# A change to a kernel

A Trainium2 kernel in raw Bass. Each change is traced through the code before it is run; then its result is given, and at the end why.

## The inputs

From the reference program:

~~~python
kernel_name = 'mk_adaln_d2_jaxref_r8_8f2392'
~~~

The reference program's inputs, by name, type and shape:

~~~text
L0_attn_hidden_states: float32 [1, 2048, 128]
L0_attn_Wq: float32 [128, 128]
L0_attn_bq: float32 [128]
L0_attn_Wk: float32 [128, 128]
L0_attn_bk: float32 [128]
L0_attn_Wv: float32 [128, 128]
L0_attn_bv: float32 [128]
L0_attn_Wo: float32 [128, 128]
L0_attn_bo: float32 [128]
L0_ffn_Wg: float32 [128, 8]
L0_ffn_bg: float32 [8]
L0_ffn_W1: float32 [8, 128, 512]
L0_ffn_b1: float32 [8, 512]
L0_ffn_W2: float32 [8, 512, 128]
L0_ffn_b2: float32 [8, 128]
L0_c: float32 [1, 128]
L0_wmod: float32 [128, 768]
L1_attn_slope_rate: float32 [8, 1, 1]
L1_attn_qkvu_w: float32 [512, 128]
L1_attn_qkvu_b: float32 [512]
L1_attn_out_w: float32 [128, 128]
L1_attn_out_b: float32 [128]
L1_attn_theta: float32 [8, 1, 16]
L1_ffn_router_W: float32 [128, 15]
L1_ffn_router_b: float32 [15]
L1_ffn_sW1: float32 [128, 128]
L1_ffn_sb1: float32 [128]
L1_ffn_sW2: float32 [128, 128]
L1_ffn_sb2: float32 [128]
L1_ffn_eW1: float32 [15, 128, 128]
L1_ffn_eb1: float32 [15, 128]
L1_ffn_eW2: float32 [15, 128, 128]
L1_ffn_eb2: float32 [15, 128]
L1_c: float32 [1, 128]
L1_wmod: float32 [128, 768]
~~~

## The kernel

This version passes the check below. Parts that the changes do not touch are left out, as marked.

~~~python
from contextlib import ExitStack
import numpy as np
import concourse.bass as bass
from concourse import mybir
F32 = mybir.dt.float32
I32 = mybir.dt.int32
ALU = mybir.AluOpType
ACT = mybir.ActivationFunctionType
AX = mybir.AxisListType
P = 128
C = 128
T = 2048
J = T // P
NS = P // 2
NG = NS // 4
TOPK = int(3 * np.log(T))
EPS_LN = 1e-5
NEG = -3.0e38
E0, H0 = 8, 512
HC = H0 // P
NB0 = T // P + E0 - 1
HEADS, HD = 8, 16
E1, TOP1 = 15, 3
EPS_RMS = 1e-6
TWO_PI = [6.28125, float(np.float32(np.round((2 * np.pi - 6.28125) * 2**20) / 2**20))]
TWO_PI.append(float(np.float32(2 * np.pi - TWO_PI[0] - TWO_PI[1])))
INV_2PI = float(np.float32(0.5 / np.pi))
ROUND = 1.5 * 2.0**23
PI_IN = 3.1415925
class Chain:
    def __init__(self, eng, sem):
        self.eng, self.sem, self.n = eng, sem, 0
    def note(self, ins):
        self.n += 1
        ins.then_inc(self.sem, 1)
        return self.n
    def wait(self, n):
        self.eng.wait_ge(self.sem, n)
    def __call__(self, ins):
        self.wait(self.note(ins))
def shape_constants():
# ... lines 42 to 68 left out
    ident = np.eye(P)
    before = np.triu(np.ones((P, P)), 1)
# ... lines 71 to 74 left out
    phase = np.tile(np.repeat([[np.pi / 2, 0.25], [0, 0]], HD, axis=0), (4, 1))
    last = np.tile(8.0 - np.arange(8), (P, 1))
    steps = np.tile(128.0 * np.arange(J), (P, 1))
    pidx = np.arange(P, dtype=float)[:, None]
    eidx = np.tile(np.arange(E0, dtype=float), (P, 1))
# ... lines 80 to 92 left out
TABLE, COLS = shape_constants()
NFIRST = COLS["dft"][0] + P
ROW_C0, ROW_C1, ROW_SB1, ROW_EB1 = 0, 1, 2, 3
ROW_QB = ROW_EB1 + E1
ROW_KB = ROW_QB + 2
ROW_TH = ROW_KB + 2
ROW_UB = ROW_TH + 2
NROWS = ROW_UB + 1
def build(nc, a, out):
    ctx = ExitStack()
    with ctx:
        def sb(name, shape, dt=F32):
            return ctx.enter_context(nc.sbuf_tensor(name, shape, dt))
        def sem(name):
            return ctx.enter_context(nc.semaphore(name))
        tab = sb("tab", [P, TABLE.shape[1]])
        def tb(name):
            at, (r, w) = COLS[name]
            return tab[0:r, at:at + w]
        ident, dft, idft, before, prev = (tb(n) for n in ("ident", "dft", "idft", "before", "prev"))
# ... lines 113 to 117 left out
        ones = sb("ones", [P, P])
        modc = sb("modc", [P, 2, 4])
        gate = sb("gate", [P, 2, 2, C])
        space_d = sb("space_d", [P, T])
        gsign, gneg, gmag = (space_d[:, 512 * k:512 * k + 512].rearrange("p (l k c) -> p l k c", l=2, k=2) for k in range(3))
        x = sb("x", [P, J, C])
        z = sb("z", [P, J, C])
        stats = sb("stats", [P, J, 6])
        mv = sb("mv", [P, J, 2])
        var_eps = sb("var_eps", [P, J])
        std = sb("std", [P, J])
        rstd = sb("rstd", [P, J])
        nmr = sb("nmr", [P, J])
# ... lines 131 to 192 left out
        slot = sb("slot", [P, J], I32)
        past = sb("past", [P, E0])
        bexp = sb("bexp", [P, 1])
        bexp_c = sb("bexp_c", [P, 1])
        bhot = sb("bhot", [P, E0])
        bhotT = sb("bhotT", [E0, P])
        bexpT = sb("bexpT", [1, P], I32)
        b1all = sb("b1all", [P, P, HC])
        zero = sb("zero", [P, C])
        w1b = space_c[:, 0:4 * H0].rearrange("p (s n) -> p s n", s=4)
        w2b = space_c[:, 4 * H0:8 * H0].rearrange("p (s k n) -> p s k n", s=4, k=HC)
        b2rows = sb("b2rows", [E0, C])
        bsel = sb("bsel", [E0, 2, P])
        xb = sb("xb", [P, 4, C])
        xTb = sb("xTb", [P, 2, P])
        b1b = sb("b1b", [P, 2, HC])
        hb = space_d[:, 0:2 * H0].rearrange("p (u n) -> p u n", u=2)
        yb = sb("yb", [P, 4, C])
        yg = z
        xsort = nc.dram_tensor("xsort", (NB0 * P, C), F32).ap()
        ysort = nc.dram_tensor("ysort", (NB0 * P, C), F32).ap()
        def block_of(it, v, back):
            c = 3 + v - back
            return 4 * it + c, c % 4, it + c // 4
        def wait_if(eng, s, value):
            if not isinstance(value, int) or value > 0:
                eng.wait_ge(s, value)
# ... lines 220 to 227 left out
        decay = sb("decay", [P, HEADS])
        decay_v = sb("decay_v", [P, HEADS, HD])
        decay_h = sb("decay_h", [P, 2, C // 2])
        total_s = sb("total_s", [P, 2, C // 2])
        cmask = wmod[:, :, :].rearrange("p l n -> p (l n)")[:, 0:HEADS * P].rearrange("p (h n) -> p h n", h=HEADS)
        space_e = sb("space_e", [P, 2 * T])
        trig = space_e[:, :].rearrange("p (g t) -> p g t", g=2)
        qk = space_a[:, :].rearrange("p (w g t) -> p w g t", w=2, g=2)
        hT3 = hT
        act4 = space_d[:, :].rearrange("p (n c) -> p n c", n=4)
        vpad = space_e[:, 0:J * 4 * 3 * HD].rearrange("p (m q a d) -> p m q a d", m=J, q=4, a=3)
        kt = space_b[:, :].rearrange("p (m g c) -> p m g c", m=J, g=2)
        run = space_c[:, 0:(J + 1) * C].rearrange("p (m g c) -> p m g c", m=J + 1, g=2)
# ... lines 241 to 243 left out
        sc = space_d[:, :].rearrange("p (u g h n) -> p u g h n", u=2, g=2, h=4)
        msq = sb("msq", [P, J])
        rms = sb("rms", [P, J])
        irms = sb("irms", [P, J])
        ssr = space_c[0:1, 0:T]
        ssq = sb("ssq", [P, J])
        uT = z[:, :, :].rearrange("p j c -> p (j c)")
        oT = hTf
        oT2 = space_b[:, 0:T]
        yT = space_b[:, T:2 * T].rearrange("c (p j) -> c p j", j=J)
        turns = state[:, :, :, :].rearrange("p m g c -> p (m g c)")
        part = space_q[:, :]
        pos = turns.bitcast(I32)
# ... lines 257 to 284 left out
        def expert_of(it, v, back):
            c = 2 + v - back
            return 2 * it + c, c % 2, it + c // 2
        ps = ctx.enter_context(nc.psum_tensor("ps", [P, 8, 512], F32))
# ... lines 289 to 292 left out
         oh_up, oh_ok, attn_up, x_ok, wo_ok, xb_ok, st_out) = (sem(n) for n in """ld_x_0 ld_x_1 got_0 got_1 got_2 got_3 ld_tab ld_tab2 ld_rows
         ld_mod ld_att fill_ok dve_seq pool_seq cols_up cols_ok silu_ok mod_up modc_ok
         gate_ok var_ok std_ok nmr_ok zV_ok zA_ok hT_up hT_ok hT_all q_ok k_ok prod_up prod_ok v0_up v0_ok lagf_up
         lagf_ok lag_up lag_ok candd_ok call_up cnt_ok cnt_up g_ok gprev_up gx_ok gh_up gh_ok toep_up
         gb_ok aT_up aT_ok oh_up oh_ok attn_up x_ok wo_ok xb_ok st_out""".split())
        (ld_moe, pool_zero, score_up, choice_ok, count_up, slot_ok, bexp_ok, bexp_up,
         bhotT_ok, b1all_up, b1all_ok, zfill, scattered, xT_up, xT_ok, b1_ok, h_up, hA_ok, hV_ok, y_up,
         y_ok, ld_w1_0, ld_w1_1, ld_w1_2, ld_w1_3, ld_w2_0, ld_w2_1, ld_w2_2, ld_w2_3, ld_xb_0, ld_xb_1, ld_xb_2, ld_xb_3,
         st_y_0, st_y_1, st_y_2, st_y_3) = (sem(n) for n in """
         ld_moe pool_zero score_up choice_ok count_up slot_ok bexp_ok bexp_up bhotT_ok
         b1all_up b1all_ok zfill scattered xT_up xT_ok b1_ok h_up hA_ok hV_ok y_up y_ok
         ld_w1_0 ld_w1_1 ld_w1_2 ld_w1_3 ld_w2_0 ld_w2_1 ld_w2_2 ld_w2_3 ld_xb_0 ld_xb_1 ld_xb_2 ld_xb_3 st_y_0 st_y_1 st_y_2 st_y_3""".split())
        (ld_l1w, ld_l1b, ld_rows2, ld_r, wT_up, wT_ok, ang_ok, angP_ok, angV_ok, trig_ok, decay_ok0, decay_ok,
         qk_up, act4_ok, qkV_ok, qkP_ok, u_up, u_ok, v_up, v_ok, vz_ok, kt_up, ktA_ok,
         ktV_ok, st_up, run_ok, total_ok, state_ok, cmask_ok, qz_ok, qdA_ok, qdP_ok, sc_up, sc_ok,
         o_up, oT_ok, oT2_ok, ssr_up, ssr_ok, ssq_in, msq_ok, rms_ok, yT_ok, logit_up,
         ldiff_ok, lexp_ok, cw_ok, cwT_up, cwT_ok, b2g_ok, base_up, eu_up, hid_ok, edb_up, accb_ok, ew2g_ok,
# ... lines 310 to 316 left out
        ld_x, got = (ld_x_0, ld_x_1), (got_0, got_1, got_2, got_3)
        ld_e, ld_e2 = (ld_e_0, ld_e_1), (ld_e2_0, ld_e2_1)
        ld_w1, ld_w2 = (ld_w1_0, ld_w1_1, ld_w1_2, ld_w1_3), (ld_w2_0, ld_w2_1, ld_w2_2, ld_w2_3)
        ld_xb, st_y = (ld_xb_0, ld_xb_1, ld_xb_2, ld_xb_3), (st_y_0, st_y_1, st_y_2, st_y_3)
        LN_V = (2, 2, 2, 3)
        def z_ready(eng, n, b):
            eng.wait_ge(zV_ok, sum(LN_V) * (n - 1) + sum(LN_V[:b + 1]))
            eng.wait_ge(zA_ok, (J - sum(LN_V)) * (n - 1) + 4 * (b + 1) - sum(LN_V[:b + 1]))
        phase = tb("phase")
        def whole_turns_off(eng, seq, g, fused):
            ang = trig[:, g, :]
            seq(eng.tensor_scalar(turns, part, ROUND, ROUND, ALU.add, ALU.subtract))
            for piece in TWO_PI:
                if fused:
                    ins = eng.scalar_tensor_tensor(out=ang, in0=turns, scalar=-piece, in1=ang, op0=ALU.mult, op1=ALU.add)
                else:
                    seq(eng.tensor_scalar(part, turns, piece, None, ALU.mult))
                    ins = eng.tensor_tensor(ang, ang, part, ALU.subtract)
                if piece != TWO_PI[-1]:
                    seq(ins)
            return ins
        psq = ps[:, 0:4, :].rearrange("p b (g m) -> p m (b g)", m=P)
        pst = ps[:, 3, :].rearrange("p (m b) -> p m b", m=8)
        def take_prod(copy, i, q):
            return copy(prod[32 * q:32 * q + 32, :, i::4], psq[32 * i:32 * i + 32, 32 * i + q:32 * i + 32:4, :])
        gbv = gb[:, :, :].rearrange("p g (i m q) -> p i q m g", i=4, q=4)
        def take_toep(copy, i, q):
            return copy(gbv[32 * i:32 * i + 32, i, q, :, :], pst[32 * q:32 * q + 32, :, i::4])
        @block.sync
        def _(eng):
# ... lines 347 to 363 left out
                    dst = rows[at:at + 2, :].rearrange("g (h s d) -> g h s d", h=4, s=2)[:, :, half, :]
                    eng.dma_start(dst, s3).then_inc(ld_rows2, 16)
            eng.dma_start(wg[:, :], a["L0_ffn_Wg"]).then_inc(ld_moe, 16)
            eng.dma_start(bg_b[:, :], a["L0_ffn_bg"].partition_broadcast(P)).then_inc(ld_moe, 16)
            eng.dma_start(b1rows[:, :], a["L0_ffn_b1"]).then_inc(ld_moe, 16)
            eng.dma_start(b2rows[:, :], a["L0_ffn_b2"]).then_inc(ld_moe, 16)
            eng.wait_ge(pool_zero, 1)
            eng.dma_start(xsort.rearrange("(b p) c -> p b c", p=P), zero[:, None, :].to_broadcast([P, NB0, C])).then_inc(zfill, 16)
            eng.dma_start(v_b[:, :], a["L1_attn_qkvu_b"][2 * C:3 * C].partition_broadcast(P)).then_inc(ld_l1b, 16)
            eng.dma_start(ob_b[:, :], a["L1_attn_out_b"].partition_broadcast(P)).then_inc(ld_l1b, 16)
            eng.dma_start(slope[:, :], a["L1_attn_slope_rate"].rearrange("h a b -> (h a b)").partition_broadcast(P)).then_inc(ld_l1b, 16)
            eng.dma_start(rw[:, :], a["L1_ffn_router_W"]).then_inc(ld_r, 16)
            eng.dma_start(rb_b[:, :], a["L1_ffn_router_b"].partition_broadcast(P)).then_inc(ld_r, 16)
            eng.dma_start(b2r[1:E1 + 1, :], a["L1_ffn_eb2"]).then_inc(ld_r, 16)
            eng.dma_start(b2r[0:1, :], a["L1_ffn_sb2"].rearrange("(a c) -> a c", a=1)).then_inc(ld_r, 16)
            def expert_id(b):
                return eng.value_load(bexpT[0:1, bass.ds(b, 1)], min_val=0, max_val=E0 - 1)
            def load_w1(b, slot_, rnd):
                e = expert_id(b)
                wait_if(eng, h_up, b - 3)
                eng.dma_start(w1b[:, slot_, :], a["L0_ffn_W1"][bass.ds(e, 1)].rearrange("e p n -> (e p) n")).then_inc(ld_w1[slot_], 16)
                return e
            def load_w2(b, slot_, rnd, e):
                wait_if(eng, y_up, b - 3)
                eng.dma_start(w2b[:, slot_, :, :], a["L0_ffn_W2"][bass.ds(e, 1)].rearrange("e (k p) n -> p (e k) n", p=P)).then_inc(ld_w2[slot_], 16)
            def step(it, v, e, last=False):
                if e is None:
                    e = expert_id(block_of(it, v, -1)[0])
                e2 = None
                if not last or v < 2:
                    e2 = load_w1(*block_of(it, v, -2))
                if not last or v < 3:
                    load_w2(*block_of(it, v, -1), e)
                return e2
            def round_of(it, last=False):
                e = None
                for v in range(4):
                    e = step(it, v, e, last)
# ... lines 402 to 404 left out
                load_w2(*block_of(0, b - 3, 0), e)
            load_w1(*block_of(0, 1, 0))
            round_of(0)
            with eng.Fori(1, (NB0 - 3) // 4 - 1) as it:
                round_of(it)
            round_of((NB0 - 3) // 4 - 1, last=True)
            def load_e(e, u, rnd):
                shared = isinstance(e, int) and e == 0
                wait_if(eng, ew2g_ok, e - 1)
                eng.dma_start(ew2[:, u, :], a["L1_ffn_sW2"] if shared else
                              a["L1_ffn_eW2"][bass.ds(e - 1, 1)].rearrange("e p n -> (e p) n")).then_inc(ld_e2[u], 16)
                wait_if(eng, eu_up, 4 * e - 4)
                eng.dma_start(ew1[:, u, :], a["L1_ffn_sW1"] if shared else
                              a["L1_ffn_eW1"][bass.ds(e - 1, 1)].rearrange("e p n -> (e p) n")).then_inc(ld_e[u], 16)
            for v in (-2, -1):
                load_e(*expert_of(0, v, 0))
# ... lines 421 to 432 left out
        def _(eng):
# ... lines 434 to 444 left out
            def layer_norm(n, spread, lag=2):
                for b in range(4 + lag):
                    if b < 4:
                        eng.wait_ge(var_ok, 4 * (n - 1) + b + 1)
                        eng.activation(std[:, 4 * b:4 * b + 4], var_eps[:, 4 * b:4 * b + 4], ACT.Sqrt).then_inc(std_ok, 1)
                    if 1 <= b < 5:
                        eng.wait_ge(nmr_ok, 4 * (n - 1) + b)
                        for j in range(4 * b - 4 + LN_V[b - 1], 4 * b):
                            eng.activation(z[:, j, :], x[:, j, :], ACT.Identity, bias=nmr[:, j:j + 1], scale=rstd[:, j:j + 1]).then_inc(zA_ok, 1)
                    if b >= lag:
                        eng.wait_ge(hT_up, 4 * (n - 1) + b - lag + 1)
                        spread(b - lag).then_inc(hT_ok, 1)
            def scaled(b):
                eng.wait_ge(modc_ok, 1)
                return eng.activation(hT[:, :, 4 * b:4 * b + 4], ps[:, b, :].rearrange("c (j m) -> c m j", m=P), ACT.Copy, scale=modc[:, 0, 1:2])
# ... lines 460 to 478 left out
                                       ACT.Copy).then_inc(wT_ok, 1)
            eng.activation(wvu[:, :], ps[:, 4, 2 * C:4 * C], ACT.Copy).then_inc(wT_ok, 1)
            eng.activation(wo1_g[:, :], ps[:, 5, 0:C], ACT.Copy).then_inc(wT_ok, 1)
            eng.wait_ge(ld_tab2, 16)
            eng.wait_ge(fill_ok, 7)
            eng.wait_ge(cols_ok, 1)
            for g in range(2):
                eng.activation(trig[:, g, :], pos, ACT.Copy, scale=cols[:, ROW_TH + g:ROW_TH + g + 1]).then_inc(ang_ok, 1)
            eng.wait_ge(ang_ok, 2)
            eng.activation(part, trig[:, 1, :], ACT.Identity, bias=phase[:, 1:2], scale=INV_2PI).then_inc(ang_ok, 1)
            eng.wait_ge(toep_up, 1)
            eng.wait_ge(fill_ok, 3)
            for i in range(4):
# ... lines 492 to 503 left out
            for g in (1, 0):
                eng.wait_ge(angV_ok, 2 - g)
                eng.activation(trig[:, g, :], trig[:, g, :], ACT.Sin).then_inc(trig_ok, 1)
            def relu_a(b, slot_, rnd):
                u = slot_ % 2
                wait_if(eng, h_up, b + 1)
                wait_if(eng, b1_ok, b + 1)
                wait_if(eng, y_up, b - 1)
                for k in range(2):
                    r = eng.activation(hb[:, u, k * P:k * P + P], ps[:, 2 + u, k * P:k * P + P], ACT.Relu, bias=b1b[:, u, k:k + 1])
                r.then_inc(hA_ok, 1)
            def load_x(b, slot_, rnd):
                wait_if(eng, xT_up, b - 3)
                eng.dma_start(xb[:, slot_, :], xsort.rearrange("(b p) c -> b p c", p=P)[bass.ds(b, 1)].rearrange("b p c -> (b p) c")).then_inc(ld_xb[slot_], 16)
            def store_y(b, slot_, rnd):
                wait_if(eng, y_ok, b + 1)
                eng.dma_start(ysort.rearrange("(b p) c -> b p c", p=P)[bass.ds(b, 1)].rearrange("b p c -> (b p) c"), yb[:, slot_, :]).then_inc(st_y[slot_], 16)
            eng.wait_ge(scattered, J * 16)
            for b in range(4):
                load_x(*block_of(0, b - 3, 0))
            for v in range(-2, 0):
                relu_a(*block_of(0, v, 1))
            load_x(*block_of(0, 1, 0))
            def round_of(it, last=False):
                for v in range(4):
                    store_y(*block_of(it, v, 3))
                    if not last or v < 2:
                        load_x(*block_of(it, v, -2))
                    relu_a(*block_of(it, v, 1))
            round_of(0)
            with eng.Fori(1, (NB0 - 3) // 4 - 1) as it:
                round_of(it)
            round_of((NB0 - 3) // 4 - 1, last=True)
            relu_a(*block_of(0, NB0 - 3, 1))
            for b in range(NB0 - 3, NB0):
                store_y(*block_of(0, b - 3, 0))
            eng.wait_ge(ld_l1b, 48)
            eng.activation(decay[:, :], slope[:, :], ACT.Exp).then_inc(decay_ok0, 1)
            layer_norm(3, lambda b: eng.activation(hT3[:, :, 4 * b:4 * b + 4], ps[:, b, :].rearrange("c (j p) -> c p j", p=P), ACT.Identity,
                                                   bias=modc[:, 1, 0:1], scale=modc[:, 1, 1:2]))
            for n in range(16):
                w, g, b = 1 - n // 8, n // 4 % 2, n % 4
# ... lines 546 to 552 left out
            for b in range(4):
                eng.wait_ge(u_up, b + 1)
                eng.activation(uT[:, 512 * b:512 * b + 512], ps[:, b, :], ACT.Identity, bias=cols[:, ROW_UB:ROW_UB + 1]).then_inc(u_ok, 1)
            for n in range(0, 8, 2):
                eng.wait_ge(kt_up, n + 1)
# ... lines 558 to 560 left out
            eng.wait_ge(qkP_ok, 4)
            def row_of(b):
                eng.wait_ge(state_ok, 2)
                eng.wait_ge(ssr_up, b + 1)
                eng.activation(ssr[0:1, 512 * b:512 * b + 512], ps[0:1, 6 + b % 2, :], ACT.Copy).then_inc(ssr_ok, 1)
            for m in range(J + 2):
# ... lines 567 to 571 left out
                    r.then_inc(qdA_ok, 1)
                if m % 4 == 1 and m > 4:
                    b = m // 4 - 1
                    eng.wait_ge(o_up, 4 * b + 4)
                    eng.activation(oT[:, 512 * b:512 * b + 512], ps[:, 4 + b % 2, :], ACT.Copy).then_inc(oT_ok, 1)
                    eng.activation(oT2[:, 512 * b:512 * b + 512], ps[:, 4 + b % 2, :], ACT.Square).then_inc(oT2_ok, 1)
                if m % 4 == 3 and m > 4:
                    row_of(m // 4 - 1)
            row_of(3)
            eng.wait_ge(msq_ok, 1)
            eng.activation(rms[:, :], msq[:, :], ACT.Sqrt).then_inc(rms_ok, 1)
            layer_norm(4, lambda b: eng.activation(h4T[:, 512 * b:512 * b + 512], ps[:, b, :], ACT.Identity, bias=modc[:, 1, 2:3],
                                                   scale=modc[:, 1, 3:4]))
            eng.wait_ge(ldiff_ok, 1)
            eng.activation(lexp[:, :, :], ldiff[:, :, :], ACT.Exp).then_inc(lexp_ok, 1)
            def relu_e(e, u, rnd):
                eng.activation(ebs[:, u:u + 1], cols[:, bass.ds(e + ROW_SB1, 1)], ACT.Copy).then_inc(ebs_ok, 1)
                eng.wait_ge(ebs_ok, e + 1)
                for b in range(4):
                    eng.wait_ge(eu_up, 4 * e + b + 1)
                    if b == 0:
                        wait_if(eng, edb_up, 4 * e - 4)
                    eng.activation(hid[:, u, 512 * b:512 * b + 512], ps[:, b, :], ACT.Relu, bias=ebs[:, u:u + 1]).then_inc(hid_ok, 1)
# ... lines 595 to 597 left out
                for v in range(2):
                    relu_e(*expert_of(it, v, 0))
        @block.gpsimd
        def _(eng):
            seq = Chain(eng, pool_seq)
            eng.memset(ones[:, :], 1.0).then_inc(fill_ok, 1)
            eng.memset(zero[:, :], 0.0).then_inc(pool_zero, 1)
            eng.memset(ind[:, :], 0.0).then_inc(fill_ok, 1)
            eng.memset(gb[:, :, :], 0.0).then_inc(fill_ok, 1)
            eng.wait_ge(fill_ok, 3)
            eng.memset(ind[:, 0:J], float(P)).then_inc(fill_ok, 1)
            eng.memset(restart[:, :, :], 1.0).then_inc(fill_ok, 1)
            eng.wait_ge(fill_ok, 5)
            eng.memset(restart[:, :, 0:1], 0.0).then_inc(fill_ok, 1)
            eng.iota(pos, pattern=[[1, T]], base=0, channel_multiplier=0).then_inc(fill_ok, 1)
            eng.wait_ge(gate_ok, 1)
            eng.wait_ge(ld_att, 8 * 16)
            eng.tensor_tensor(wo_g[:, :], wqkvo[:, 3, :], gate[:, 0, 0, :], ALU.mult).then_inc(wo_ok, 1)
            seq(eng.tensor_tensor(bo_g[:, :], bo_b[:, :], gate[:, 0, 0, :], ALU.mult))
            z_ready(eng, 1, 3)
            eng.tensor_tensor(x[:, :, :], x[:, :, :], bo_g[:, None, :].to_broadcast([P, J, C]), ALU.add).then_inc(xb_ok, 1)
            eng.wait_ge(ang_ok, 3)
            whole_turns_off(eng, seq, 1, fused=False).then_inc(angP_ok, 1)
            eng.wait_ge(slot_ok, 1)
            eng.wait_ge(zfill, 16)
            for j in range(J):
                eng.indirect_dma_start(out=xsort, out_offset=bass.IndirectOffsetOnAxis(ap=slot[:, j:j + 1], axis=0),
                                       in_=z[:, j, :], in_offset=None).then_inc(scattered, 16)
            eng.wait_ge(wT_ok, 10)
            eng.tensor_tensor(wo1_g[:, :], wo1_g[:, :], gate[:, 1, 0, :], ALU.mult).then_inc(wo_ok, 1)
            for k in range(4):
                eng.wait_ge(st_y[k], 16 * ((NB0 - 1 - k) // 4 + 1))
            for j in range(J):
                eng.indirect_dma_start(out=yg[:, j, :], out_offset=None, in_=ysort,
                                       in_offset=bass.IndirectOffsetOnAxis(ap=slot[:, j:j + 1], axis=0)).then_inc(got[j // 4], 16)
            seq(eng.tensor_tensor(ob_g[:, :], ob_b[:, :], gate[:, 1, 0, :], ALU.mult))
            eng.wait_ge(angV_ok, 2)
            eng.memset(qd[:, :, :, :, :], 0.0).then_inc(qz_ok, 1)
            eng.wait_ge(decay_ok, 1)
            eng.tensor_tensor(cmask[:, :, :], tb("causal")[:, None, :].to_broadcast([P, HEADS, P]),
                              decay_v[:, :, 0:1].to_broadcast([P, HEADS, P]), ALU.mult).then_inc(cmask_ok, 1)
            eng.wait_ge(trig_ok, 2)
            for n in range(3, 16, 4):
# ... lines 641 to 646 left out
            def spread_q(m):
                if m >= 2:
                    eng.wait_ge(sc_up, m - 1)
                for h in range(2, 4):
                    eng.tensor_copy(qd[32 * h:32 * h + 32, m % 2, :, h, :], qk[32 * h:32 * h + 32, 0, :, m * P:m * P + P]).then_inc(qdP_ok, 1)
                    eng.wait_ge(qdP_ok, 2 * m + h - 1)
# ... lines 653 to 659 left out
            def gate_w(e, u, rnd):
                wait_if(eng, ld_e2[u], 16 * (rnd + 1))
                wait_if(eng, edb_up, 4 * e - 4)
                eng.tensor_tensor(ew2g[:, u, :], ew2[:, u, :], gate[:, 1, 1, :], ALU.mult).then_inc(ew2g_ok, 1)
# ... lines 664 to 666 left out
        def _(eng):
# ... lines 668 to 767 left out
            def normalised(n, b):
                z_ready(eng, n, b)
                for j in range(4 * b, 4 * b + 4):
                    mm = eng.transpose(ps[:, b, (j % 4) * P:(j % 4 + 1) * P], z[:, j, :], ident)
                mm.then_inc(hT_up, 1)
# ... lines 773 to 787 left out
            eng.wait_ge(bexp_ok, 1)
            eng.transpose(ps[0:1, 0, 0:P], bexp_c[:, :], ident)
            eng.transpose(ps[0:E0, 1, 0:P], bhot[:, :], ident).then_inc(bexp_up, 1)
            eng.wait_ge(bhotT_ok, 1)
            for k in range(HC):
                mm = eng.matmul(ps[:, 7, k * P:k * P + P], b1rows[:, k * P:k * P + P], bhotT[:, :], start=True, stop=True)
            mm.then_inc(b1all_up, 1)
            def turn(b, slot_, rnd):
                u = slot_ % 2
                wait_if(eng, ld_xb[slot_], 16 * (rnd + 1))
                wait_if(eng, xT_ok, b - 1)
                eng.transpose(ps[:, u, 0:P], xb[:, slot_, :], ident).then_inc(xT_up, 1)
            def up(b, slot_, rnd):
                u = slot_ % 2
                wait_if(eng, xT_ok, b + 1)
                wait_if(eng, hA_ok, b - 1)
                wait_if(eng, hV_ok, b - 1)
                wait_if(eng, ld_w1[slot_], 16 * (rnd + 1))
                for k in range(HC):
                    mm = eng.matmul(ps[:, (2 if k < 2 else 6) + u, k * P:k * P + P], w1b[:, slot_, k * P:k * P + P], xTb[:, u, :], start=True, stop=True)
                mm.then_inc(h_up, 1)
            def down(b, slot_, rnd):
                u = slot_ % 2
                wait_if(eng, hA_ok, b + 1)
                wait_if(eng, hV_ok, b + 1)
                wait_if(eng, y_ok, b - 1)
                wait_if(eng, ld_w2[slot_], 16 * (rnd + 1))
                for k in range(HC):
                    eng.matmul(ps[:, 4 + u, 0:C], hb[:, u, k * P:k * P + P], w2b[:, slot_, k, :], start=k == 0, stop=False)
                eng.matmul(ps[:, 4 + u, 0:C], bsel[:, u, :], b2rows[:, :], start=False, stop=True).then_inc(y_up, 1)
            eng.wait_ge(b1all_ok, 1)
            turn(*block_of(0, -3, 0))
# ... lines 820 to 877 left out
            def scores(m):
                eng.wait_ge(qdA_ok, m + 1)
                eng.wait_ge(qdP_ok, 2 * m + 2)
                if m >= 2:
                    eng.wait_ge(sc_ok, 2 * m - 2)
                for g in range(2):
                    mm = eng.matmul(ps[:, 2 * (m % 2) + g, :], qk[:, 1, g, m * P:m * P + P], qd[:, m % 2, g, :, :].rearrange("p h n -> p (h n)"),
                                    start=True, stop=True)
                mm.then_inc(sc_up, 1)
# ... lines 887 to 905 left out
            def squares(b):
                eng.wait_ge(oT2_ok, b + 1)
                if b >= 2:
                    eng.wait_ge(ssr_ok, b - 1)
                eng.matmul(ps[0:1, 6 + b % 2, :], ones[:, 0:1], oT2[:, 512 * b:512 * b + 512], start=True, stop=True).then_inc(ssr_up, 1)
# ... lines 911 to 939 left out
            def up_e(e, u, rnd):
                wait_if(eng, ld_e[u], 16 * (rnd + 1))
                for b in range(4):
                    wait_if(eng, hid_ok, 4 * e - 3 + b)
                    eng.matmul(ps[:, b, :], ew1[:, u, :], h4T[:, 512 * b:512 * b + 512], start=True, stop=True).then_inc(eu_up, 1)
            def down_e(e, u, rnd):
                eng.wait_ge(ew2g_ok, e + 1)
                for b in range(4):
                    eng.wait_ge(hid_ok, 4 * e + b + 1)
                    wait_if(eng, accb_ok, 4 * e - 3 + b)
                    for j in range(4 * b, 4 * b + 4):
                        mm = eng.matmul(ps[:, 4 + b, (j % 4) * P:(j % 4 + 1) * P], hid[:, u, j * P:j * P + P], ew2g[:, u, :], start=True, stop=True)
                    mm.then_inc(edb_up, 1)
# ... lines 953 to 979 left out
        def _(eng):
            seq = Chain(eng, dve_seq)
            def layer_norm(n, fetch):
                for b in range(5):
                    js, before_ = slice(4 * b, 4 * b + 4), slice(4 * b - 4, 4 * b)
                    if b < 4:
                        arrived, value = fetch(b)
                    if b >= 1:
                        eng.wait_ge(std_ok, 4 * (n - 1) + b)
                        inverted = seq.note(eng.reciprocal(rstd[:, before_], std[:, before_]))
                    if b < 4:
                        eng.wait_ge(arrived, value)
                        for j in range(4 * b, 4 * b + 4):
                            ins = eng.bn_stats(stats[:, j, :], x[:, j, :])
                        stats_done = seq.note(ins)
                    if b >= 1:
                        seq.wait(inverted)
                        eng.scalar_tensor_tensor(out=nmr[:, before_], in0=mv[:, before_, 0], scalar=-1.0, in1=rstd[:, before_], op0=ALU.mult,
                                                 op1=ALU.mult).then_inc(nmr_ok, 1)
                    if b < 4:
                        seq.wait(stats_done)
                        for j in range(4 * b, 4 * b + 4):
                            ins = eng.bn_aggr(mv[:, j, :], stats[:, j, :])
                        mv_done = seq.note(ins)
                    if b >= 1:
                        for j in range(4 * b - 4, 4 * b - 4 + LN_V[b - 1]):
                            eng.tensor_scalar(z[:, j, :], x[:, j, :], mv[:, j, 0:1], rstd[:, j:j + 1], ALU.subtract, ALU.mult).then_inc(zV_ok, 1)
                    if b < 4:
                        seq.wait(mv_done)
                        eng.tensor_scalar(var_eps[:, js], mv[:, js, 1], EPS_LN, None, ALU.add).then_inc(var_ok, 1)
# ... lines 1010 to 1038 left out
            def largest(dst, src, w1, w2):
                seq(eng.max(dst[:, 0:8], src))
                seq(eng.match_replace(w1, dst[:, 0:8], src, NEG))
                seq(eng.max(dst[:, 8:16], w1))
                seq(eng.match_replace(w2, dst[:, 8:16], w1, NEG))
                seq(eng.max(dst[:, 16:24], w2))
# ... lines 1045 to 1078 left out
            def add_attention(b):
                eng.wait_ge(attn_up, b + 1)
                eng.tensor_tensor(x[:, 4 * b:4 * b + 4, :], ps[:, 4 + b, :], x[:, 4 * b:4 * b + 4, :], ALU.add).then_inc(x_ok, 1)
                return x_ok, b + 1
# ... lines 1083 to 1108 left out
            seq(eng.tensor_reduce(slot_f[:, :], place3[:, :, :].rearrange("p e j -> p j e"), AX.X, ALU.add))
            eng.tensor_copy(slot[:, :], slot_f[:, :]).then_inc(slot_ok, 1)
            seq(eng.tensor_scalar(past[:, :], bend[:, :], tb("pidx")[:, 0:1], None, ALU.is_le))
            seq(eng.tensor_reduce(bexp[:, :], past[:, :], AX.X, ALU.add))
            seq(eng.tensor_scalar(bexp_c[:, :], bexp[:, :], E0 - 1.0, None, ALU.min))
            eng.tensor_scalar(bhot[:, :], tb("eidx"), bexp_c[:, 0:1], None, ALU.is_equal).then_inc(bexp_ok, 1)
            eng.wait_ge(bexp_up, 1)
            eng.tensor_copy(bexpT[:, :], ps[0:1, 0, 0:P]).then_inc(bexp_ok, 1)
            eng.tensor_copy(bhotT[:, :], ps[0:E0, 1, 0:P]).then_inc(bhotT_ok, 1)
            eng.wait_ge(b1all_up, 1)
            eng.tensor_copy(b1all[:, :, :].rearrange("p b k -> p k b"), ps[:, 7, :].rearrange("p (k b) -> p k b", k=HC)).then_inc(b1all_ok, 1)
            eng.wait_ge(ang_ok, 4)
            eng.tensor_scalar(trig[:, 1, :], trig[:, 1, :], PI_IN, -PI_IN, ALU.min, ALU.max).then_inc(angV_ok, 1)
            seq(eng.tensor_scalar(part, trig[:, 0, :], INV_2PI, phase[:, 1:2], ALU.mult, ALU.add))
            seq(whole_turns_off(eng, seq, 0, fused=True))
            seq(eng.tensor_scalar(trig[:, 0, :], trig[:, 0, :], phase[:, 0:1], PI_IN, ALU.add, ALU.min))
            eng.tensor_scalar(trig[:, 0, :], trig[:, 0, :], -PI_IN, None, ALU.max).then_inc(angV_ok, 1)
            def scale_x(b, slot_, rnd):
                u = slot_ % 2
                wait_if(eng, xT_up, b + 1)
                wait_if(eng, h_up, b - 1)
                eng.tensor_scalar(xTb[:, u, :], ps[:, u, 0:P], modc[:, 0, 3:4], modc[:, 0, 2:3], ALU.mult, ALU.add).then_inc(xT_ok, 1)
                wait_if(eng, hA_ok, b - 1)
                wait_if(eng, hV_ok, b - 1)
                eng.tensor_copy(b1b[:, u, :], b1all[:, bass.ds(b, 1), :].rearrange("p b k -> p (b k)")).then_inc(b1_ok, 1)
            def relu_v(b, slot_, rnd):
                u = slot_ % 2
                wait_if(eng, y_up, b - 1)
                eng.tensor_copy(bsel[:, u, :], bhotT[:, bass.ds(b, 1)].to_broadcast([E0, P]))
                wait_if(eng, h_up, b + 1)
                wait_if(eng, b1_ok, b + 1)
                for k in range(2, HC):
                    r = eng.tensor_scalar(hb[:, u, k * P:k * P + P], ps[:, 6 + u, k * P:k * P + P], b1b[:, u, k:k + 1], 0.0, ALU.add, ALU.max)
                r.then_inc(hV_ok, 1)
            def gate_y(b, slot_, rnd):
                u = slot_ % 2
                wait_if(eng, y_up, b + 1)
                wait_if(eng, st_y[slot_], 16 * rnd)
                eng.tensor_tensor(yb[:, slot_, :], ps[:, 4 + u, 0:C], gate[:, 0, 1, :], ALU.mult).then_inc(y_ok, 1)
# ... lines 1148 to 1167 left out
            eng.wait_ge(decay_ok0, 1)
            seq(eng.tensor_scalar(decay_v[:, :, :], decay[:, :, None].to_broadcast([P, HEADS, HD]), -1.0, None, ALU.add))
            hm = tb("head")
            eng.tensor_tensor(decay_h[:, :, :], decay_v[:, :, :].rearrange("p (g h) d -> p g (h d)", g=2), hm[:, None, :].to_broadcast([P, 2, 64]),
                              ALU.mult).then_inc(decay_ok, 1)
            def add_experts(b):
                eng.wait_ge(got[b], 4 * 16)
                eng.tensor_tensor(x[:, 4 * b:4 * b + 4, :], x[:, 4 * b:4 * b + 4, :], yg[:, 4 * b:4 * b + 4, :], ALU.add).then_inc(x_ok, 1)
                return x_ok, 4 + b + 1
            layer_norm(3, add_experts)
            eng.wait_ge(trig_ok, 2)
            for n in range(16):
                w, g, b = 1 - n // 8, n // 4 % 2, n % 4
# ... lines 1181 to 1185 left out
            for b in range(4):
                eng.wait_ge(v_up, b + 1)
                for odd in range(2):
                    pair = lambda t: t.rearrange("p (q a d) -> p q a d", q=4, a=2)[:, :, odd, :]
                    eng.tensor_tensor(vpad[:, 4 * b:4 * b + 4, :, 2 * odd, :],
                                      ps[:, 4 + b, :].rearrange("p (m q a d) -> p m q a d", m=4, q=4, a=2)[:, :, :, odd, :],
                                      pair(v_b[:, :])[:, None, :, :].to_broadcast([P, 4, 4, HD]), ALU.add).then_inc(v_ok, 1)
            for n in range(1, 8, 2):
                eng.wait_ge(kt_up, n + 1)
# ... lines 1195 to 1211 left out
            def mask(m):
                eng.wait_ge(sc_up, m + 1)
                if m >= 2:
                    eng.wait_ge(o_up, m - 1)
                for g in range(2):
                    eng.tensor_tensor(sc[:, m % 2, g, :, :], ps[:, 2 * (m % 2) + g, :].rearrange("p (h n) -> p h n", h=4),
                                      cmask[:, 4 * g:4 * g + 4, :], ALU.mult).then_inc(sc_ok, 1)
# ... lines 1219 to 1238 left out
            def add_linear_attention(b):
                eng.wait_ge(attn_up, 4 + b + 1)
                for j in range(4 * b, 4 * b + 4):
                    r = eng.scalar_tensor_tensor(out=x[:, j, :], in0=ps[:, b, (j % 4) * P:(j % 4 + 1) * P], scalar=irms[:, j:j + 1], in1=x[:, j, :],
                                                 op0=ALU.mult, op1=ALU.add)
                r.then_inc(x_ok, 1)
                return x_ok, 8 + b + 1
# ... lines 1246 to 1277 left out
            def add_e(e, u, rnd):
                for b in range(4):
                    eng.wait_ge(edb_up, 4 * e + b + 1)
                    for j in range(4 * b, 4 * b + 4):
                        w = cw[:, j, e:e + 1] if isinstance(e, int) else cw[:, j, bass.ds(e, 1)]
                        r = eng.scalar_tensor_tensor(out=x[:, j, :], in0=ps[:, 4 + b, (j % 4) * P:(j % 4 + 1) * P], scalar=w, in1=x[:, j, :],
                                                     op0=ALU.mult, op1=ALU.add)
                    r.then_inc(accb_ok, 1)
                eng.wait_ge(accb_ok, 4 * e + 4)
# ... lines 1287 to 1292 left out
OUT = (1, T, C)
def kernel(**inputs):
# ... lines 1295 to 1298 left out
    for name, v in (*inputs.items(), ("table", TABLE)):
        v = np.ascontiguousarray(v)
        arrays[name] = v
        aps[name] = nc.dram_tensor(name, v.shape, mybir.dt.from_np(v.dtype), kind="ExternalInput").ap()
    out = nc.dram_tensor("out", OUT, F32, kind="ExternalOutput").ap()
    build(nc, aps, out)
    got = run_bass_kernel_spmd(nc, [arrays], core_ids=[0])
    return got.results[0]["out"]
~~~

## The check

Each version is built for the chip and then run in the instruction-level simulator with its race detector on. The run must end, and the outputs must be finite and agree with the reference within bounds. A version can fail by a data race, a semaphore race, a deadlock, NaN or inf, wrong values, a read of memory that it has not written, or a refusal by the build. The simulator fills memory that was never written with NaN and refuses most reads of bytes that still belong to an earlier tile.

## Change 1, to the kernel above

~~~diff
--- before.py
+++ after.py
@@ -121,7 +121,9 @@
         space_d = sb("space_d", [P, T])
         gsign, gneg, gmag = (space_d[:, 512 * k:512 * k + 512].rearrange("p (l k c) -> p l k c", l=2, k=2) for k in range(3))
         x = sb("x", [P, J, C])
-        z = sb("z", [P, J, C])
+        z_id = sb("z_id", [P, J * (C + 1)])
+        by_token = lambda t: t.rearrange("p (j c) -> p j c", c=C + 1)
+        z = by_token(z_id[:, :])[:, :, 0:C]
         stats = sb("stats", [P, J, 6])
         mv = sb("mv", [P, J, 2])
         var_eps = sb("var_eps", [P, J])
@@ -198,19 +200,19 @@
         bhotT = sb("bhotT", [E0, P])
         bexpT = sb("bexpT", [1, P], I32)
         b1all = sb("b1all", [P, P, HC])
-        zero = sb("zero", [P, C])
         w1b = space_c[:, 0:4 * H0].rearrange("p (s n) -> p s n", s=4)
         w2b = space_c[:, 4 * H0:8 * H0].rearrange("p (s k n) -> p s k n", s=4, k=HC)
         b2rows = sb("b2rows", [E0, C])
         bsel = sb("bsel", [E0, 2, P])
-        xb = sb("xb", [P, 4, C])
+        xb = sb("xb", [P, 4, C + 1])
+        ids = sb("ids", [P, NB0], I32)
         xTb = sb("xTb", [P, 2, P])
         b1b = sb("b1b", [P, 2, HC])
         hb = space_d[:, 0:2 * H0].rearrange("p (u n) -> p u n", u=2)
         yb = sb("yb", [P, 4, C])
         yg = z
-        xsort = nc.dram_tensor("xsort", (NB0 * P, C), F32).ap()
-        ysort = nc.dram_tensor("ysort", (NB0 * P, C), F32).ap()
+        xsort = nc.dram_tensor("xsort", (NB0 * P, C + 1), F32).ap()
+        ytok = nc.dram_tensor("ytok", (T + NB0 * P, C), F32).ap()
         def block_of(it, v, back):
             c = 3 + v - back
             return 4 * it + c, c % 4, it + c // 4
@@ -231,6 +233,7 @@
         total_s = sb("total_s", [P, 2, C // 2])
         cmask = wmod[:, :, :].rearrange("p l n -> p (l n)")[:, 0:HEADS * P].rearrange("p (h n) -> p h n", h=HEADS)
         space_e = sb("space_e", [P, 2 * T])
+        unused = space_e[:, 0:NB0 * (C + 1)]
         trig = space_e[:, :].rearrange("p (g t) -> p g t", g=2)
         qk = space_a[:, :].rearrange("p (w g t) -> p w g t", w=2, g=2)
         hT3 = hT
@@ -247,7 +250,7 @@
         irms = sb("irms", [P, J])
         ssr = space_c[0:1, 0:T]
         ssq = sb("ssq", [P, J])
-        uT = z[:, :, :].rearrange("p j c -> p (j c)")
+        uT = z_id[:, 0:T]
         oT = hTf
         oT2 = space_b[:, 0:T]
         yT = space_b[:, T:2 * T].rearrange("c (p j) -> c p j", j=J)
@@ -296,11 +299,11 @@
          lagf_ok lag_up lag_ok candd_ok call_up cnt_ok cnt_up g_ok gprev_up gx_ok gh_up gh_ok toep_up
          gb_ok aT_up aT_ok oh_up oh_ok attn_up x_ok wo_ok xb_ok st_out""".split())
         (ld_moe, pool_zero, score_up, choice_ok, count_up, slot_ok, bexp_ok, bexp_up,
-         bhotT_ok, b1all_up, b1all_ok, zfill, scattered, xT_up, xT_ok, b1_ok, h_up, hA_ok, hV_ok, y_up,
+         bhotT_ok, b1all_ok, zfill, id_ok, scattered, xT_up, xT_ok, b1_ok, h_up, hA_ok, hV_ok, y_up,
          y_ok, ld_w1_0, ld_w1_1, ld_w1_2, ld_w1_3, ld_w2_0, ld_w2_1, ld_w2_2, ld_w2_3, ld_xb_0, ld_xb_1, ld_xb_2, ld_xb_3,
          st_y_0, st_y_1, st_y_2, st_y_3) = (sem(n) for n in """
          ld_moe pool_zero score_up choice_ok count_up slot_ok bexp_ok bexp_up bhotT_ok
-         b1all_up b1all_ok zfill scattered xT_up xT_ok b1_ok h_up hA_ok hV_ok y_up y_ok
+         b1all_ok zfill id_ok scattered xT_up xT_ok b1_ok h_up hA_ok hV_ok y_up y_ok
          ld_w1_0 ld_w1_1 ld_w1_2 ld_w1_3 ld_w2_0 ld_w2_1 ld_w2_2 ld_w2_3 ld_xb_0 ld_xb_1 ld_xb_2 ld_xb_3 st_y_0 st_y_1 st_y_2 st_y_3""".split())
         (ld_l1w, ld_l1b, ld_rows2, ld_r, wT_up, wT_ok, ang_ok, angP_ok, angV_ok, trig_ok, decay_ok0, decay_ok,
          qk_up, act4_ok, qkV_ok, qkP_ok, u_up, u_ok, v_up, v_ok, vz_ok, kt_up, ktA_ok,
@@ -367,8 +370,8 @@
             eng.dma_start(bg_b[:, :], a["L0_ffn_bg"].partition_broadcast(P)).then_inc(ld_moe, 16)
             eng.dma_start(b1rows[:, :], a["L0_ffn_b1"]).then_inc(ld_moe, 16)
             eng.dma_start(b2rows[:, :], a["L0_ffn_b2"]).then_inc(ld_moe, 16)
-            eng.wait_ge(pool_zero, 1)
-            eng.dma_start(xsort.rearrange("(b p) c -> p b c", p=P), zero[:, None, :].to_broadcast([P, NB0, C])).then_inc(zfill, 16)
+            eng.wait_ge(pool_zero, 3)
+            eng.dma_start(xsort.rearrange("(b p) c -> p b c", p=P), by_token(unused)).then_inc(zfill, 16)
             eng.dma_start(v_b[:, :], a["L1_attn_qkvu_b"][2 * C:3 * C].partition_broadcast(P)).then_inc(ld_l1b, 16)
             eng.dma_start(ob_b[:, :], a["L1_attn_out_b"].partition_broadcast(P)).then_inc(ld_l1b, 16)
             eng.dma_start(slope[:, :], a["L1_attn_slope_rate"].rearrange("h a b -> (h a b)").partition_broadcast(P)).then_inc(ld_l1b, 16)
@@ -408,6 +411,10 @@
             with eng.Fori(1, (NB0 - 3) // 4 - 1) as it:
                 round_of(it)
             round_of((NB0 - 3) // 4 - 1, last=True)
+            for k in range(4):
+                eng.wait_ge(st_y[k], 16 * ((NB0 - 1 - k) // 4 + 1))
+            for b in range(4):
+                eng.dma_start(yg[:, 4 * b:4 * b + 4, :], ytok[0:T].rearrange("(p j) c -> p j c", j=J)[:, 4 * b:4 * b + 4, :]).then_inc(got[b], 16)
             def load_e(e, u, rnd):
                 shared = isinstance(e, int) and e == 0
                 wait_if(eng, ew2g_ok, e - 1)
@@ -482,6 +489,7 @@
             eng.wait_ge(ld_tab2, 16)
             eng.wait_ge(fill_ok, 7)
             eng.wait_ge(cols_ok, 1)
+            eng.wait_ge(zfill, 16)
             for g in range(2):
                 eng.activation(trig[:, g, :], pos, ACT.Copy, scale=cols[:, ROW_TH + g:ROW_TH + g + 1]).then_inc(ang_ok, 1)
             eng.wait_ge(ang_ok, 2)
@@ -514,10 +522,8 @@
                 r.then_inc(hA_ok, 1)
             def load_x(b, slot_, rnd):
                 wait_if(eng, xT_up, b - 3)
+                wait_if(eng, id_ok, b - 3)
                 eng.dma_start(xb[:, slot_, :], xsort.rearrange("(b p) c -> b p c", p=P)[bass.ds(b, 1)].rearrange("b p c -> (b p) c")).then_inc(ld_xb[slot_], 16)
-            def store_y(b, slot_, rnd):
-                wait_if(eng, y_ok, b + 1)
-                eng.dma_start(ysort.rearrange("(b p) c -> b p c", p=P)[bass.ds(b, 1)].rearrange("b p c -> (b p) c"), yb[:, slot_, :]).then_inc(st_y[slot_], 16)
             eng.wait_ge(scattered, J * 16)
             for b in range(4):
                 load_x(*block_of(0, b - 3, 0))
@@ -526,7 +532,6 @@
             load_x(*block_of(0, 1, 0))
             def round_of(it, last=False):
                 for v in range(4):
-                    store_y(*block_of(it, v, 3))
                     if not last or v < 2:
                         load_x(*block_of(it, v, -2))
                     relu_a(*block_of(it, v, 1))
@@ -535,8 +540,6 @@
                 round_of(it)
             round_of((NB0 - 3) // 4 - 1, last=True)
             relu_a(*block_of(0, NB0 - 3, 1))
-            for b in range(NB0 - 3, NB0):
-                store_y(*block_of(0, b - 3, 0))
             eng.wait_ge(ld_l1b, 48)
             eng.activation(decay[:, :], slope[:, :], ACT.Exp).then_inc(decay_ok0, 1)
             layer_norm(3, lambda b: eng.activation(hT3[:, :, 4 * b:4 * b + 4], ps[:, b, :].rearrange("c (j p) -> c p j", p=P), ACT.Identity,
@@ -575,8 +578,8 @@
                     eng.wait_ge(o_up, 4 * b + 4)
                     eng.activation(oT[:, 512 * b:512 * b + 512], ps[:, 4 + b % 2, :], ACT.Copy).then_inc(oT_ok, 1)
                     eng.activation(oT2[:, 512 * b:512 * b + 512], ps[:, 4 + b % 2, :], ACT.Square).then_inc(oT2_ok, 1)
-                if m % 4 == 3 and m > 4:
-                    row_of(m // 4 - 1)
+                if m % 4 == 0 and m >= 8:
+                    row_of(m // 4 - 2)
             row_of(3)
             eng.wait_ge(msq_ok, 1)
             eng.activation(rms[:, :], msq[:, :], ACT.Sqrt).then_inc(rms_ok, 1)
@@ -601,7 +604,7 @@
         def _(eng):
             seq = Chain(eng, pool_seq)
             eng.memset(ones[:, :], 1.0).then_inc(fill_ok, 1)
-            eng.memset(zero[:, :], 0.0).then_inc(pool_zero, 1)
+            eng.memset(unused, 0.0).then_inc(pool_zero, 1)
             eng.memset(ind[:, :], 0.0).then_inc(fill_ok, 1)
             eng.memset(gb[:, :, :], 0.0).then_inc(fill_ok, 1)
             eng.wait_ge(fill_ok, 3)
@@ -609,6 +612,9 @@
             eng.memset(restart[:, :, :], 1.0).then_inc(fill_ok, 1)
             eng.wait_ge(fill_ok, 5)
             eng.memset(restart[:, :, 0:1], 0.0).then_inc(fill_ok, 1)
+            eng.iota(by_token(z_id[:, :].bitcast(I32))[:, :, C], pattern=[[1, J]], base=0, channel_multiplier=J).then_inc(pool_zero, 1)
+            eng.wait_ge(pool_zero, 1)
+            eng.iota(by_token(unused.bitcast(I32))[:, :, C], pattern=[[P, NB0]], base=T, channel_multiplier=1).then_inc(pool_zero, 1)
             eng.iota(pos, pattern=[[1, T]], base=0, channel_multiplier=0).then_inc(fill_ok, 1)
             eng.wait_ge(gate_ok, 1)
             eng.wait_ge(ld_att, 8 * 16)
@@ -619,17 +625,23 @@
             eng.wait_ge(ang_ok, 3)
             whole_turns_off(eng, seq, 1, fused=False).then_inc(angP_ok, 1)
             eng.wait_ge(slot_ok, 1)
+            eng.wait_ge(pool_zero, 3)
             eng.wait_ge(zfill, 16)
             for j in range(J):
                 eng.indirect_dma_start(out=xsort, out_offset=bass.IndirectOffsetOnAxis(ap=slot[:, j:j + 1], axis=0),
-                                       in_=z[:, j, :], in_offset=None).then_inc(scattered, 16)
+                                       in_=by_token(z_id[:, :])[:, j, :], in_offset=None).then_inc(scattered, 16)
             eng.wait_ge(wT_ok, 10)
             eng.tensor_tensor(wo1_g[:, :], wo1_g[:, :], gate[:, 1, 0, :], ALU.mult).then_inc(wo_ok, 1)
-            for k in range(4):
-                eng.wait_ge(st_y[k], 16 * ((NB0 - 1 - k) // 4 + 1))
-            for j in range(J):
-                eng.indirect_dma_start(out=yg[:, j, :], out_offset=None, in_=ysort,
-                                       in_offset=bass.IndirectOffsetOnAxis(ap=slot[:, j:j + 1], axis=0)).then_inc(got[j // 4], 16)
+            for b in range(NB0 + 3):
+                if b < NB0:
+                    eng.wait_ge(ld_xb[b % 4], 16 * (b // 4 + 1))
+                    eng.tensor_copy(ids[:, b:b + 1], xb[:, b % 4, C:C + 1].bitcast(I32)).then_inc(id_ok, 1)
+                if b >= 3:
+                    c = b - 3
+                    eng.wait_ge(y_ok, c + 1)
+                    eng.wait_ge(id_ok, c + 1)
+                    eng.indirect_dma_start(out=ytok, out_offset=bass.IndirectOffsetOnAxis(ap=ids[:, c:c + 1], axis=0),
+                                           in_=yb[:, c % 4, :], in_offset=None).then_inc(st_y[c % 4], 16)
             seq(eng.tensor_tensor(ob_g[:, :], ob_b[:, :], gate[:, 1, 0, :], ALU.mult))
             eng.wait_ge(angV_ok, 2)
             eng.memset(qd[:, :, :, :, :], 0.0).then_inc(qz_ok, 1)
@@ -791,12 +803,12 @@
             eng.wait_ge(bhotT_ok, 1)
             for k in range(HC):
                 mm = eng.matmul(ps[:, 7, k * P:k * P + P], b1rows[:, k * P:k * P + P], bhotT[:, :], start=True, stop=True)
-            mm.then_inc(b1all_up, 1)
+            mm.then_inc(bexp_up, 1)
             def turn(b, slot_, rnd):
                 u = slot_ % 2
                 wait_if(eng, ld_xb[slot_], 16 * (rnd + 1))
                 wait_if(eng, xT_ok, b - 1)
-                eng.transpose(ps[:, u, 0:P], xb[:, slot_, :], ident).then_inc(xT_up, 1)
+                eng.transpose(ps[:, u, 0:P], xb[:, slot_, 0:C], ident).then_inc(xT_up, 1)
             def up(b, slot_, rnd):
                 u = slot_ % 2
                 wait_if(eng, xT_ok, b + 1)
@@ -1115,7 +1127,7 @@
             eng.wait_ge(bexp_up, 1)
             eng.tensor_copy(bexpT[:, :], ps[0:1, 0, 0:P]).then_inc(bexp_ok, 1)
             eng.tensor_copy(bhotT[:, :], ps[0:E0, 1, 0:P]).then_inc(bhotT_ok, 1)
-            eng.wait_ge(b1all_up, 1)
+            eng.wait_ge(bexp_up, 2)
             eng.tensor_copy(b1all[:, :, :].rearrange("p b k -> p k b"), ps[:, 7, :].rearrange("p (k b) -> p k b", k=HC)).then_inc(b1all_ok, 1)
             eng.wait_ge(ang_ok, 4)
             eng.tensor_scalar(trig[:, 1, :], trig[:, 1, :], PI_IN, -PI_IN, ALU.min, ALU.max).then_inc(angV_ok, 1)
@@ -1171,7 +1183,7 @@
             eng.tensor_tensor(decay_h[:, :, :], decay_v[:, :, :].rearrange("p (g h) d -> p g (h d)", g=2), hm[:, None, :].to_broadcast([P, 2, 64]),
                               ALU.mult).then_inc(decay_ok, 1)
             def add_experts(b):
-                eng.wait_ge(got[b], 4 * 16)
+                eng.wait_ge(got[b], 16)
                 eng.tensor_tensor(x[:, 4 * b:4 * b + 4, :], x[:, 4 * b:4 * b + 4, :], yg[:, 4 * b:4 * b + 4, :], ALU.add).then_inc(x_ok, 1)
                 return x_ok, 4 + b + 1
             layer_norm(3, add_experts)
~~~

### Trace

1. Hunks in order.
- `z` becomes a view of `z_id` [128, 16·129]; column 128 of each token holds an id.
- `zero` removed; `xb` [128,4,129]; new `ids` [128,23] I32; `xsort` rows 129 wide; `ysort` replaced by `ytok` with 2048+2944 rows.
- `unused` is columns 0:2967 of `space_e`, shared with `trig` and `vpad`.
- `uT = z_id[:, 0:T]`.
- Semaphores: `b1all_up` out, `id_ok` in.
- Sync: fill of `xsort` from `unused` after `pool_zero` 3.
- Sync: waits on `st_y`, four loads `ytok` to `yg` on `got[b]`.
- ScalarE: `wait_ge(zfill, 16)` before writing `trig`.
- ScalarE: `load_x` waits on `id_ok`; `store_y` removed in three places.
- ScalarE: `row_of` moved to m = 8, 12, 16.
- GpSimd: memset of `unused`, two iotas, all on `pool_zero`.
- GpSimd: `pool_zero` 3 before the scatter of 129-wide rows; the gather is replaced by a loop of id copies and scatters to `ytok` on `st_y`.
- TensorE: `b1all` matmuls increment `bexp_up`; `turn` reads `xb[:, slot_, 0:C]`.
- VectorE: waits `bexp_up` 2 and `got[b]` 16.

2. Sizes. NB0 = 16+8−1 = 23. `unused` has 23·129 = 2967 columns, inside 4096. SBUF changes by +64 bytes (`z_id`), −512 (`zero`), +16 (`xb`), +92 (`ids`) per partition, a net shrink. One semaphore leaves and one arrives. The semaphore tuple and the name string both read `bhotT_ok b1all_ok zfill id_ok scattered`, so names line up.

3. `pool_zero`. Increments: memset of `unused` (A), iota into `z_id` (B), iota into `unused` (C). B is issued before `eng.wait_ge(pool_zero, 1)`, which guards C overwriting A's column 128. Can B meet the wait of 1 while A is unfinished? The Trainium skill, "GPSIMD Engine Reference", states that each Q7 core serves its own 16 partitions and starts the next instruction as soon as it finishes its share of the one before, and that an instruction completes only when all eight cores are done. B therefore cannot complete before every core has passed A. More firmly, `eng.wait_ge(fill_ok, 3)` and `eng.wait_ge(fill_ok, 5)` stand between A and B and wait on memsets issued after A. A and C touch the same partitions from the same cores. The waits for 3 need all three increments, which is the total. The value 1 comes from A.

4. Readers of `unused` against `trig`. The fill DMA reads `space_e[:, 0:2967]` after `pool_zero` 3. `trig[:, 0]` is columns 0:2048 and `trig[:, 1]` is 2048:4096, so both overlap. The first printed writer is the ScalarE Copy, now behind `wait_ge(zfill, 16)`. GpSimd writes `trig` after `ang_ok` 3; VectorE after `ang_ok` 4 and its own chain. All follow the fill. Could `zfill` wait on ScalarE? Sync needs only `pool_zero` 3, and the iotas come before `gate_ok` on GpSimd. The sync lines 347 to 363 are left out. No printed cycle exists.

5. Id values. Token iota: p·16 + j, range 0..2047, unique. The reload `ytok[0:T].rearrange("(p j) c -> p j c", j=J)` puts row p·16+j at `yg[p, j]`, which matches. Padding iota: 2048 + 128·b + p, largest 2048+2816+127 = 4991, inside 4992 rows. `xsort` row b·128+p takes `by_token(unused)[p, b]`: zeros plus that id. Every id within one scatter is distinct. Each token lands in one `slot`, so each of rows 0..2047 of `ytok` is written once, and unwritten padding rows above 2047 are never read.

6. Is column 128 of `z_id` intact at the scatter? `z` writers touch columns 0:128 of each token only. The scatter waits on `pool_zero` 3 for B. `uT` covers `z_id[:, 0:2048]`, ids included, but is written after layer norm 3, long past the scatter. It lies in the same tensor as `z`, covering a subset of the tensor, so the waits that kept `uT` from `z` cover the same phases; some sit in left-out lines.

7. The id copy. `tensor_copy` I32 to I32 on GpSimd, SBUF to SBUF, values below 2^24, exact even through fp32. Offset 128·4 bytes is aligned. TensorE excludes the id column. DMAs move the bits unchanged; the bit patterns are small subnormals, not NaN. The wait `ld_xb[b % 4] >= 16 * (b // 4 + 1)`: b=0 slot 0 value 16, b=9 slot 1 value 48, b=22 slot 2 value 96. `block_of` gives slot c%4 and round b//4, the same. Reuse of the slot: `load_x(b)` waits `id_ok >= b - 3`, which means the copy of block b−4 is complete. For b=4 that is 1; for b=22 it is 19. The next increment of `ld_xb` on a slot cannot come before GpSimd's wait is passed.

8. Deadlock in the pipeline. GpSimd at trip b: id copy b, then scatter c = b−3 after `y_ok` c+1. Id copy b thus follows scatter b−4, needing `y_ok` b−3. `load_x(B)` needs copy B−4, hence `y_ok >= B-7`, block B−8 gated. ScalarE at step c0 = 4·it+3+v loads block c0+2, then runs `relu_a` on c0−1. The load needs block c0−6 gated, whose relu ran five steps earlier. The removed `store_y` waited on `y_ok` for block c0−3 at the same point, a tighter demand. `gate_y(b)` needs `st_y[slot] >= 16*rnd`, the scatter of b−4, issued at GpSimd trip b−1, after `ld_xb` of block b−1. That load is issued at ScalarE step b−3 and needs block b−9 gated and `xT_up` b−4. No cycle. Prologue: `load_x(4)` waits `id_ok` 1, needing only load 0 and GpSimd past `wT_ok` 10, a ScalarE count printed earlier in its stream. Loads run to block 22: last round it=4, v=1 gives 16+6.

9. Waits lost with `store_y`: `y_ok` b+1 on ScalarE. `relu_a` keeps `h_up`, `b1_ok`, `y_up`; its banks 2+u and `hb` do not depend on `y_ok`. After the loop ScalarE's layer norm waits on `var_ok`, which follows `got`, which follows all `st_y`. The gather's old waits move to sync: totals 96, 96, 96, 80 for k = 0..3, matching 6, 6, 6, 5 scatters. The write of `yg` over `z` follows `st_y`, hence `scattered`, the last reader of `z`. Each `got[b]` has one DMA, so 16 is right. `got` may be used in left-out lines only as printed here.

10. GpSimd's later work (`ob_g`, `qd`, `cmask`) followed the `st_y` waits before; now it follows `y_ok` 23 only. The outstanding scatters read `yb` and `ids` and write `ytok`, separate tensors from `ob_g` and `wmod`; the definition of `qd` is left out. On sync, `load_e` comes after the `st_y` waits, only later than before; those waits do not depend on layer 1.

11. `bexp_up`. First increment by the transpose, second by the matmuls behind `bhotT_ok` 1, which VectorE raises after its wait on `bexp_up` 1. The two values are strictly ordered.

12. `row_of`. The loop runs m = 0..17. Old calls: m = 7, 11, 15 for b = 0, 1, 2. New: m = 8, 12, 16 for the same b. `oT2` for b is written at m = 5, 9, 13, 17. `squares(2)` waits `ssr_ok` 1 (now m=8), and `squares(3)` waits `ssr_ok` 2 (m=12). `squares(2)` needs `oT2_ok` 3 from m=13 anyway, so the one-step delay adds no cycle. The placement of `squares` on TensorE is left out; a later wait for `ssr_up` only asks less of it.

13. Weighing. No fault is found in the printed lines. The riskiest new accesses are the GpSimd read of `xb[:, b % 4, C:C + 1]` against the next load, closed by `wait_if(eng, id_ok, b - 3)`, and the iota over the memset of `unused`, closed by `eng.wait_ge(pool_zero, 1)`. That last wait, with B in flight, is the likeliest place for a semaphore complaint. The forecast is a pass.

Verdict before the run: it passes the check (chance of passing: 66 in 100).

### Result

The version passed the check.

## Why change 1 passed

A near version was refused by the build:

~~~text
AssertionError: matmul output partition dimension mismatch: expected 129 (lhsT free dimension), but got 128
  line 1316, in kernel: build(nc, aps, out)
  line 678, in build: @block.tensor
  line 831, in _: turn(*block_of(0, -3, 0))
  line 811, in turn: eng.transpose(ps[:, u, 0:P], xb[:, slot_, :], ident).then_inc(xT_up, 1)
~~~

From that version to this one:

~~~diff
--- before.py
+++ after.py
@@ -809,5 +809,5 @@
                 wait_if(eng, ld_xb[slot_], 16 * (rnd + 1))
                 wait_if(eng, xT_ok, b - 1)
-                eng.transpose(ps[:, u, 0:P], xb[:, slot_, :], ident).then_inc(xT_up, 1)
+                eng.transpose(ps[:, u, 0:P], xb[:, slot_, 0:C], ident).then_inc(xT_up, 1)
             def up(b, slot_, rnd):
                 u = slot_ % 2
~~~

The change widens `xb` to `[P, 4, C + 1]`, 129 columns, so that each row carries its token id. Every reader of `xb` that wants data must drop the last column. The reader most easily missed is `turn`, and `xb[:, slot_, 0:C]` keeps it right.

The rule comes from the message: the output's partition count must equal the free size of the operand taken as lhsT. The near version passed `xb[:, slot_, :]`, free size 129, into `ps[:, u, 0:P]`, 128 partitions, and the build stopped with "expected 129 (lhsT free dimension), but got 128". The kernel before the change had that same slice, protected there by `xb` being `[P, 4, C]`.

The orderings hold by printed waits. `wait_if(eng, id_ok, b - 3)` keeps a load off a slot until the id copy of block b−4 is complete. `eng.wait_ge(zfill, 16)` keeps `trig` off `unused` until the fill has read it. The `st_y` waits, 96, 96, 96, 80, precede the loads from `ytok`. `eng.wait_ge(fill_ok, 3)` precedes both iotas and two of the three memsets it counts, `ind` and `gb`, are issued after the memset of `unused`.

Removing any of these waits was not run, and nothing was run on a chip.

The trace in hindsight. Step 7 named the deciding point, "TensorE excludes the id column"; steps 3, 4, 7 and 9 closed the orderings.

Step 3 is false in "wait on memsets issued after A": the counts of 3 and 5 include the `ones` memset, issued before A; the others follow A, so the order stands.

Step 8 holds: step c0 runs the relu of block c0−1, so block c0−6 had its relu at step c0−5, five steps earlier.

Steps 4, 6, 9, 10 and 12 rested on left-out lines. The run settles, for the simulator, the doubt over `eng.wait_ge(pool_zero, 1)` and the moved `row_of`.

To carry over. When a tile gains an extra column for an id, list every reader of that tile and check each slice against the new width; a TensorE transpose needs its input's free size equal to the output's partition count.
